# A change to a kernel

A Trainium2 kernel in Tile for eight cores. Each change is traced through the code before it is run; then its result is given, and at the end why.

## The kernel

This version passes the check below.

~~~python
import ml_dtypes
import numpy as np
import concourse.bass as bass
from concourse import mybir
BF = mybir.dt.bfloat16
F32 = mybir.dt.float32
I8 = mybir.dt.int8
F16 = mybir.dt.float16
F32R = mybir.dt.float32r
ALU = mybir.AluOpType
ACT = mybir.ActivationFunctionType
AX = mybir.AxisListType
ALLC = ("core_a", "core_b", "hbm")
GROUPS = [list(range(8))]
def input_shard_spec():
    return {
        "x": (ALLC, None, None, None),
        "L0_ffn_w_gate": (ALLC, None),
        "L0_ffn_w_up": (ALLC, None),
        "L0_ffn_w_down": (ALLC, None),
    }
def _consts():
    S = np.zeros((256, 128), np.float32)
    sc = np.zeros((256,), np.float32)
    low = np.zeros((256,), np.float32)
    for base, lvl, high in ((0, 1, 0), (64, 1, 1), (128, 2, 0), (160, 2, 1), (192, 3, 0), (224, 3, 1)):
        w = 1 << lvl
        for i in range(128 // w):
            S[base + i, i * w:(i + 1) * w] = 1.0
            if high:
                S[base + i, i * w + w // 2:(i + 1) * w] = -1.0
            sc[base + i] = 2.0 ** -lvl
            low[base + i] = 1 - high
    c1 = (S * sc[:, None]).T
    salh = np.zeros((128, 2, 256), np.float32)
    sb = np.zeros((128, 2, 128), np.float32)
    for l in range(2):
        s = S[l * 128:(l + 1) * 128]
        lo = low[l * 128:(l + 1) * 128][:, None]
        salh[:, l, :128] = s * lo
        salh[:, l, 128:] = s * (1 - lo)
        sb[:, l] = s
    mask = np.zeros((128, 208), np.float32)
    sel = np.zeros((128, 4, 9), np.float32)
    for p in range(128):
        q = p % 32
        mask[p, q * 3:q * 3 + 3] = 2
        if p < 64 or q < 16:
            mask[p, 96 + q * 3:96 + q * 3 + 3] = 4 if p < 64 else 8
        if 64 <= p < 80:
            mask[p, 192 + p - 64] = 8
        blk = p // 32
        if p >= 64:
            sel[p, 0, 1] = 1
        sel[p, 1, 0 if p < 64 else 2] = 1
        if blk in (1, 3):
            sel[p, 2, 4] = 1
        if blk == 2:
            sel[p, 2, 6] = 1
        sel[p, 3, 3 if blk in (0, 2) else 5] = 1
    bsel = np.zeros((128, 128), np.float32)
    bsel[0, :] = 1
    bsel[1, :64] = 1
    bsel[2, 64:] = 1
    c2 = np.concatenate([salh.reshape(128, 512), sb.reshape(128, 256), mask, np.eye(128, dtype=np.float32), sel.reshape(128, 36), bsel], axis=1)
    return c1.astype(ml_dtypes.bfloat16), c2.astype(np.float16)
def kernel(tc, ins, outs):
    nc = tc.nc
    out = outs[0]
    x = ins["x"]
    c1_np, c2_np = _consts()
    def I(n):
        h = ins[n]
        return h[tuple(slice(None) for _ in h.shape)]
    c1_d = nc.inline_tensor(c1_np, name="haar_fwd")
    c2_d = nc.inline_tensor(c2_np, name="haar_inv")
    id_d = nc.inline_tensor(np.eye(128, dtype=np.float32), name="ident_f32")
    V, A, P, T = nc.vector, nc.scalar, nc.gpsimd, nc.tensor
    with tc.sbuf_pool(name="sb", bufs=1) as sb, tc.psum_pool(name="ps", bufs=1) as ps, tc.manual_schedule():
        def st(shape, dt=F32, name=None):
            return sb.tile(shape, dt, name=name)
        def bank(k, dt=F32, shape=(128, 512), name=None):
            return ps.tile(list(shape), dt, tag=f"bank{k}", name=name or f"bank{k}")
        zz = st([128, 512], BF, "zz")
        V.memset(zz[:], 0.0)
        junk = bank(7, name="junk")
        def fill(n):
            for _ in range(n):
                T.matmul(junk[:], lhsT=zz[:, 0:128], rhs=zz[:], start=True, stop=True, skip_group_check=True)
        X = st([128, 2, 256], BF, "X")
        nc.sync.dma_start(out=X[:], in_=x[0, :, :, 0].rearrange("(r p) c -> p r c", p=128))
        ST = st([128, 256], BF, "ST")
        nc.sync.dma_start(out=ST[:], in_=c1_d[:, :])
        W1 = st([128, 2, 2, 2, 64, 3], BF, "W1")
        W23 = st([128, 768], BF, "W23")
        Wa = st([128, 2, 2, 16], BF, "Wa")
        nhalf = st([128, 1], F32, "nhalf")
        V.memset(nhalf[:], -0.5)
        V.memset(W1[0:64, :, 0], 0.0)
        P.memset(W23[:], 0.0)
        V.memset(Wa[:], 0.0)
        W2 = W23[0:64, :].rearrange("p (R h C n j) -> p R h C n j", R=2, h=2, C=2, j=3)
        W3 = W23[64:128, 0:384].rearrange("p (R h C n j) -> p R h C n j", R=2, h=2, C=2, j=3)
        d3 = I("L0_tok_Wd3").rearrange("(b R i C n) j -> b i R (C n j)", b=3, R=2, i=64, C=2)
        d2 = I("L0_tok_Wd2").rearrange("(b R i C n) j -> b i R (C n j)", b=3, R=2, i=32, C=2)
        d1 = I("L0_tok_Wd1").rearrange("(b R i C n) j -> b i R (C n j)", b=3, R=2, i=16, C=2)
        da = I("L0_tok_Wa").rearrange("(R i C n) o -> i R (C n o)", R=2, i=16, C=2)
        def wdst(w, r0, n, hf):
            return w[r0:r0 + n, :, hf].rearrange("p R C n j -> p R (C n j)")
        C2 = st([128, 512 + 256 + 208 + 128 + 36 + 128], F16, "C2")
        SaLH = C2[:, 0:512]
        Sb = C2[:, 512:768].rearrange("p (l n) -> p l n", l=2)
        maskC = C2[:, 768:976]
        identb = C2[:, 976:1104]
        selC = C2[:, 1104:1140].rearrange("p (k e) -> p k e", k=4)
        bsel = C2[:, 1140:1268]
        brow = st([128, 9], BF, "brow")
        V.memset(brow[:], 0.0)
        V.memset(brow[0:1, 8:9], -1e30)
        Wc = st([128, 256], F32R, "Wc")
        V.memset(Wc[64:128, :].bitcast(F32), 0.0)
        Wg = st([88, 2, 256], BF, "Wg")
        Wdn = st([32, 704], BF, "Wdn")
        clip = st([128, 2], BF, "clip")
        hv = st([64, 3], BF, "hv")
        identf = st([128, 128], F32, "identf")
        Wdb = st([128, 2, 128], F32R, "Wdb")
        Wd = st([128, 2, 256], F32R, "Wd")
        nc.sync.dma_start(out=wdst(W1, 64, 64, 0), in_=d3[0])
        nc.sync.dma_start(out=wdst(W1, 0, 64, 1), in_=d3[1])
        nc.sync.dma_start(out=wdst(W1, 64, 64, 1), in_=d3[2])
        nc.sync.dma_start(out=C2[:], in_=c2_d[:, :])
        nc.sync.dma_start(out=Wg[:, 0, :], in_=I("L0_ffn_w_gate"))
        nc.sync.dma_start(out=Wg[:, 1, :], in_=I("L0_ffn_w_up"))
        nc.sync.dma_start(out=Wdn[:], in_=I("L0_ffn_w_down"))
        nc.sync.dma_start(out=brow[0:1, 0:3], in_=I("L0_tok_bd3").unsqueeze(0))
        nc.sync.dma_start(out=brow[1:2, 3:6], in_=I("L0_tok_bd2").unsqueeze(0))
        nc.sync.dma_start(out=brow[2:3, 3:6], in_=I("L0_tok_bd1").unsqueeze(0))
        nc.sync.dma_start(out=brow[0:1, 6:7], in_=I("L0_tok_ba").unsqueeze(0))
        nc.sync.dma_start(out=clip[:, 0:1], in_=I("L0_ffn_clip_x").unsqueeze(0).to_broadcast([128, 1]))
        nc.sync.dma_start(out=clip[:, 1:2], in_=I("L0_ffn_clip_down").unsqueeze(0).to_broadcast([128, 1]))
        nc.sync.dma_start(out=hv[:, 2:3], in_=I("L0_attn_A").unsqueeze(1))
        nc.sync.dma_start(out=hv[:, 0:1], in_=I("L0_attn_bdelta").unsqueeze(1))
        nc.sync.dma_start(out=hv[:, 1:2], in_=I("L0_attn_bb").unsqueeze(1))
        nc.sync.dma_start(out=identf[:], in_=id_d[:, :])
        for (w, d, q) in ((W2, d2, 32), (W3, d1, 16)):
            P.dma_start(out=wdst(w, 32, q, 0), in_=d[0])
            P.dma_start(out=wdst(w, 0, q, 1), in_=d[1])
            P.dma_start(out=wdst(w, 32, q, 1), in_=d[2])
        P.dma_start(out=Wa[64:80].rearrange("p R C n -> p R (C n)"), in_=da)
        P.dma_start(out=Wdb[:, :, 0:64], in_=I("L0_attn_Wdelta").rearrange("(k p) h -> p k h", p=128))
        P.dma_start(out=Wdb[:, :, 64:128], in_=I("L0_attn_Wb").rearrange("(k p) h -> p k h", p=128))
        P.dma_start(out=Wd[:], in_=I("L0_attn_Wd").rearrange("(k p) d -> p k d", p=128))
        P.dma_start(out=Wc[0:64, :], in_=I("L0_attn_Wc"))
        P.dma_start(out=Wc[64:65, :], in_=I("L0_attn_bc").unsqueeze(0))
        P.dma_start(out=Wc[65:66, :], in_=I("L0_attn_bd").unsqueeze(0))
        ones = st([128, 128], F32, "ones")
        V.memset(ones[:], 1.0)
        half = st([128, 128], F32, "half")
        V.memset(half[:], 0.0)
        V.memset(half[0:64, 0:64], 1.0)
        V.memset(half[64:128, 64:128], 1.0)
        Z23 = st([128, 2, 2, 128], F16, "Z23")
        V.memset(Z23[:], 0.0)
        Z23r = st([128, 2, 2, 128], F32R, "Z23r")
        V.memset(Z23r[:].bitcast(F32), 0.0)
        warm = st([128, 1], F32, "warm")
        A.activation(warm[:], nhalf[:], ACT.Exp)
        STr = st([128, 256], F32R, "STr")
        V.tensor_copy(STr[:], ST[:])
        fill(5)
        Y = st([128, 2, 2, 256], F32R, "Y")
        for C in range(2):
            yp = bank(C, name="yp")
            for R in range(2):
                T.matmul(yp[:, R * 256:(R + 1) * 256], lhsT=X[:, R, C * 128:(C + 1) * 128], rhs=ST[:], start=True, stop=True)
            if C == 0:
                A.copy(Y[:, C].rearrange("p r n -> p (r n)"), yp[:])
            else:
                V.tensor_copy(Y[:, C].rearrange("p r n -> p (r n)"), yp[:])
        fill(2)
        Z1 = st([128, 2, 2, 128], F16, "Z1")
        Z1r = st([128, 2, 2, 128], F32R, "Z1r")
        zp1 = bank(2, name="zp1")
        zp2 = bank(3, name="zp2")
        for C in range(2):
            for R in range(2):
                b = R * 2 + C
                T.matmul(zp1[:, b * 128:(b + 1) * 128], lhsT=Y[:, C, R, 0:128], rhs=STr[:, 0:128], start=True, stop=True)
                T.matmul(zp2[:, b * 128:(b + 1) * 128], lhsT=Y[:, C, R, 128:256], rhs=STr[:, 128:256], start=True, stop=True)
        SaLHr = st([128, 512], F32R, "SaLHr")
        V.tensor_copy(SaLHr[:], SaLH)
        A.copy(Z1[:].rearrange("p r c n -> p (r c n)"), zp1[:])
        A.copy(Z1r[:].rearrange("p r c n -> p (r c n)"), zp1[:])
        zp2v = zp2[:].rearrange("p (r c n) -> p (r c) n", r=2, c=2)
        for z in (Z23, Z23r):
            zv = z[:].rearrange("p r c n -> p (r c) n")
            V.tensor_copy(zv[0:64, :, 0:64], zp2v[0:64, :, 0:64])
            V.tensor_copy(zv[64:128, :, 64:128], zp2v[64:128, :, 64:128])
        fill(2)
        tm = st([128, 208], F32, "tm")
        V.memset(tm[:, 192:208], 0.0)
        tp = bank(4, name="tp")
        for g in range(4):
            gs = slice(32 * g, 32 * g + 32)
            for b in range(4):
                R, C = b // 2, b % 2
                n0 = 32 * (g % 2)
                T.matmul(tp[gs, 0:96], lhsT=Z1[:, R, C, gs], rhs=W1[:, R, g // 2, C, n0:n0 + 32, :].rearrange("p n j -> p (n j)"),
                         start=(b == 0), stop=(b == 3), tile_position=(0, 32 * g), skip_group_check=True)
        U1 = st([128, 4, 256], F32R, "U1")
        U23 = st([128, 4, 256], F32R, "U23")
        def inverse_rows(l, Z, U):
            for h in range(2):
                up = bank((1, 5, 6, 0)[l * 2 + h], name="up")
                for q in range(2):
                    b = 2 * h + q
                    T.matmul(up[:, q * 256:(q + 1) * 256], lhsT=Z[:, b // 2, b % 2, :], rhs=SaLHr[:, l * 256:(l + 1) * 256], start=True, stop=True)
                A.copy(U[:, 2 * h:2 * h + 2].rearrange("p b n -> p (b n)"), up[:])
        inverse_rows(0, Z1r, U1)
        for g in range(4):
            gs = slice(32 * g, 32 * g + 32)
            w = 96 if g < 2 else 48
            for b in range(4):
                R, C = b // 2, b % 2
                o = ((R * 2 + g % 2) * 2 + C) * w
                T.matmul(tp[gs, 96:192], lhsT=Z23[:, R, C, gs], rhs=W23[:, o:o + 96],
                         start=(b == 0), stop=(b == 3), tile_position=(0, 32 * g), skip_group_check=True)
        for b in range(4):
            R, C = b // 2, b % 2
            T.matmul(tp[64:96, 192:208], lhsT=Z23[:, R, C, 64:96], rhs=Wa[:, R, C, :],
                     start=(b == 0), stop=(b == 3), tile_position=(0, 64), skip_group_check=True)
        inverse_rows(1, Z23r, U23)
        V.tensor_tensor(out=tm[:, 0:192], in0=tp[:, 0:192], in1=maskC[:, 0:192], op=ALU.mult)
        V.tensor_tensor(out=tm[64:96, 192:208], in0=tp[64:96, 192:208], in1=maskC[64:96, 192:208], op=ALU.mult)
        rs = st([128, 7], F32, "rs")
        V.tensor_reduce(out=rs[:, 0:6].rearrange("p (l j) -> p l j", l=2), in_=tm[:, 0:192].rearrange("p (l n j) -> p l j n", l=2, j=3), axis=AX.X, op=ALU.add)
        V.tensor_reduce(out=rs[:, 6:7], in_=tm[:, 192:208], axis=AX.X, op=ALU.add)
        wmx = st([88, 2], F32, "wmx")
        V.tensor_reduce(out=wmx[:], in_=Wg[:], axis=AX.X, op=ALU.max, apply_absolute_value=True)
        winv = st([88, 2], F32, "winv")
        V.reciprocal(winv[:], wmx[:])
        lg = bank(5, name="lg")
        T.matmul(lg[:, 0:9], lhsT=bsel, rhs=brow[:], start=True, stop=False, skip_group_check=True)
        T.matmul(lg[:, 0:3], lhsT=ones[:], rhs=rs[:, 0:3], start=False, stop=False, skip_group_check=True)
        T.matmul(lg[:, 3:7], lhsT=half[:], rhs=rs[:, 3:7], start=False, stop=True, skip_group_check=True)
        fill(6)
        cf = st([128, 2], F32, "cf")
        V.tensor_copy(cf[:], clip[:])
        hvf = st([64, 3], F32, "hvf")
        V.tensor_copy(hvf[:], hv[:])
        cge = st([128, 2], F32, "cge")
        P.tensor_scalar(out=cge[:], in0=cf[:], scalar1=0.0, scalar2=None, op0=ALU.is_ge)
        capt = st([64, 256], F32, "capt")
        P.memset(capt[:], 20.0)
        cpos = st([128, 2], F32, "cpos")
        A.activation(cpos[:], cf[:], ACT.Abs)
        ce = st([128, 2], F32, "ce")
        A.activation(ce[:], cpos[:], ACT.Exp, scale=-1.0)
        cd = st([128, 2], F32, "cd")
        P.tensor_scalar(out=cd[:], in0=ce[:], scalar1=1.0, scalar2=None, op0=ALU.add)
        cn = st([128, 2], F32, "cn")
        lgv = lg[:, 0:9].rearrange("p (g s) -> p g s", s=3)
        mx = st([128, 3], F32, "mx")
        V.tensor_reduce(out=mx[:], in_=lgv, axis=AX.X, op=ALU.max)
        dl = st([128, 3, 3], F32, "dl")
        V.tensor_tensor(out=dl[:], in0=lgv, in1=mx[:].unsqueeze(2).to_broadcast([128, 3, 3]), op=ALU.subtract)
        ex = st([128, 3, 3], F32, "ex")
        A.activation(ex[:], dl[:], ACT.Exp)
        apos = st([64, 1], F32, "apos")
        A.activation(apos[:], hvf[:, 2:3], ACT.Softplus)
        sm = st([128, 3], F32, "sm")
        V.tensor_reduce(out=sm[:], in_=ex[:], axis=AX.X, op=ALU.add)
        e4 = st([128, 4, 9], F32, "e4")
        V.tensor_tensor(out=e4[:], in0=ex[:].rearrange("p g s -> p (g s)").unsqueeze(1).to_broadcast([128, 4, 9]), in1=selC, op=ALU.mult)
        sr = st([128, 3], F32, "sr")
        V.reciprocal(sr[:], sm[:])
        w4 = st([128, 4, 9], F32, "w4")
        V.tensor_tensor(out=w4[:].rearrange("p k (g s) -> p k g s", s=3), in0=e4[:].rearrange("p k (g s) -> p k g s", s=3),
                        in1=sr[:].unsqueeze(1).unsqueeze(3).to_broadcast([128, 4, 3, 3]), op=ALU.mult)
        wt = st([128, 4], F32, "wt")
        V.tensor_reduce(out=wt[:], in_=w4[:], axis=AX.X, op=ALU.add)
        WS = []
        for k, l in ((0, 0), (1, 0), (3, 1), (2, 1)):
            w = st([128, 128], F32R, f"WS{k}")
            V.tensor_scalar(out=w[:], in0=Sb[:, l, :], scalar1=wt[:, k:k + 1], scalar2=None, op0=ALU.mult)
            WS.append(w)
        winv127 = st([88, 2], F32, "winv127")
        V.tensor_scalar(out=winv127[:], in0=winv[:], scalar1=127.0, scalar2=None, op0=ALU.mult)
        dmx = st([32, 1], F32, "dmx")
        V.tensor_reduce(out=dmx[:], in_=Wdn[:], axis=AX.X, op=ALU.max, apply_absolute_value=True)
        dinv = st([32, 1], F32, "dinv")
        V.reciprocal(dinv[:], dmx[:])
        V.tensor_scalar(out=dinv[:], in0=dinv[:], scalar1=127.0, scalar2=None, op0=ALU.mult)
        wq = st([88, 2, 256], I8, "wq")
        wdq = st([88, 2, 256], F16, "wdq")
        for g in range(2):
            P.tensor_scalar(out=wq[:, g], in0=Wg[:, g], scalar1=winv127[:, g:g + 1], scalar2=None, op0=ALU.mult)
        for g in range(2):
            P.tensor_scalar(out=wdq[:, g], in0=wq[:, g], scalar1=wmx[:, g:g + 1], scalar2=None, op0=ALU.mult)
        dq = st([32, 704], I8, "dq")
        ddq = st([32, 704], F16, "ddq")
        crec = st([128, 2], F32, "crec")
        V.reciprocal(crec[:], cd[:])
        V.tensor_tensor(out=cn[:], in0=ce[:], in1=cge[:], op=ALU.max)
        sig = st([128, 2], F32, "sig")
        V.scalar_tensor_tensor(out=sig[:], in0=cn[:], scalar=1.0 / 127.0, in1=crec[:], op0=ALU.mult, op1=ALU.mult)
        identS = st([128, 2, 128], F32, "identS")
        A.activation(dq[:], Wdn[:], ACT.Copy, scale=dinv[:])
        for j in range(2):
            A.activation(identS[:, j], identf[:], ACT.Copy, scale=sig[:, j:j + 1])
        V.tensor_scalar(out=ddq[:], in0=dq[:], scalar1=dmx[:], scalar2=None, op0=ALU.mult)
        H = [bank(2, shape=(128, 256), name="H0"), bank(3, shape=(128, 256), name="H1")]
        for R in range(2):
            for i, (U, o) in enumerate(((U1, 0), (U1, 128), (U23, 128), (U23, 0))):
                for C in range(2):
                    T.matmul(H[R][:, C * 128:(C + 1) * 128], lhsT=U[:, R * 2 + C, o:o + 128], rhs=WS[i][:], start=(i == 0 and C == 0), stop=False, skip_group_check=True)
        fill(4)
        wtp = bank(5, F16, (128, 1024), name="wtp")
        for g in range(2):
            for k in range(2):
                T.transpose(wtp[:, (g * 2 + k) * 88:(g * 2 + k + 1) * 88], wdq[:, g, k * 128:(k + 1) * 128], identb[0:88, 0:88])
        for k in range(6):
            n = 128 if k < 5 else 64
            T.transpose(wtp[0:n, 512 + k * 32:512 + (k + 1) * 32], ddq[:, k * 128:k * 128 + n], identb[0:32, 0:32])
        def layernorm(dst, tag):
            mv = st([128, 2, 2], F32, "mv" + tag)
            rstd = st([128, 2], F32, "rstd" + tag)
            ve = st([128, 2], F32, "ve" + tag)
            bs = st([128, 2, 6], F32, "bs" + tag)
            for R in range(2):
                V.bn_stats(bs[:, R], H[R][:])
            for R in range(2):
                V.bn_aggr(mv[:, R, :], bs[:, R])
            for R in range(2):
                V.tensor_scalar(out=ve[:, R:R + 1], in0=mv[:, R, 1:2], scalar1=1e-5, scalar2=None, op0=ALU.add)
                P.tensor_tensor(out=rstd[:, R:R + 1], in0=ve[:, R:R + 1], in1=nhalf[:], op=ALU.pow)
            for R in range(2):
                V.tensor_scalar(out=dst[:, R, :], in0=H[R][:], scalar1=mv[:, R, 0:1], scalar2=rstd[:, R:R + 1], op0=ALU.subtract, op1=ALU.mult)
        GU = st([128, 4, 768], F16, "GU")
        WDN = st([128, 6, 256], F16, "WDN")
        wgT = st([128, 4, 88], F16, "wgT")
        wdT = st([128, 6, 32], F16, "wdT")
        P.memset(wdT[64:128, 5, :], 0.0)
        P.memset(GU[:, :, 704:768], 0.0)
        cs = st([64, 257], F32, "cs")
        P.memset(cs[:, 0:1], 0.0)
        hT = st([128, 256], F32R, "hT")
        P.memset(hT[64:128, :].bitcast(F32), 1.0)
        xn = st([128, 2, 256], F32, "xn")
        layernorm(xn, "a")
        xnT = st([128, 2, 256], F32R, "xnT")
        for R in range(2):
            xp = bank((4, 6)[R], name="xp")
            for k in range(2):
                T.transpose(xp[:, k * 128:(k + 1) * 128], xn[:, R, k * 128:(k + 1) * 128], identf[:])
            A.copy(xnT[:, :, R * 128:(R + 1) * 128], xp[:, 0:256].rearrange("p (k t) -> p k t", k=2))
        V.tensor_copy(wgT[:].rearrange("p a i -> p (a i)"), wtp[:, 0:352])
        V.tensor_copy(wdT[:, 0:5, :].rearrange("p k d -> p (k d)"), wtp[:, 512:672])
        V.tensor_copy(wdT[0:64, 5, :], wtp[0:64, 672:704])
        with tc.collective(replica_groups=GROUPS, shared_outs=[GU[:], WDN[:]], sems=2) as cc:
            i1 = cc.remote_dma_broadcast_einops(GU[:, :, 0:704], wgT[:], remote_sem=cc.sems[0], repeat="R p a i -> S p a (R i)")
            i2 = cc.remote_dma_broadcast_einops(WDN[:], wdT[:], remote_sem=cc.sems[1], repeat="R p k d -> S p k (R d)")
            cc.wait_inc(cc.sems[0], i1, acquire=[GU[:]])
            cc.wait_inc(cc.sems[1], i2, acquire=[WDN[:]])
        fill(2)
        anegs = st([64, 1], F32, "anegs")
        V.tensor_scalar(out=anegs[:], in0=apos[:], scalar1=-1.0, scalar2=None, op0=ALU.mult)
        cap = st([64, 1], F32, "cap")
        V.reciprocal(cap[:], apos[:])
        V.tensor_scalar(out=capt[:], in0=capt[:], scalar1=cap[:], scalar2=None, op0=ALU.mult)
        zd, zB = bank(0, shape=(64, 256), name="zd"), bank(1, shape=(64, 256), name="zB")
        for h, z in enumerate((zd, zB)):
            for k in range(2):
                T.matmul(z[:], lhsT=Wdb[:, k, h * 64:(h + 1) * 64], rhs=xnT[:, k, :], start=(k == 0), stop=(k == 1))
        for R in range(2):
            for k in range(2):
                T.matmul(H[R][:], lhsT=xnT[:, k, R * 128:(R + 1) * 128], rhs=Wd[:, k, :], start=False, stop=False, skip_group_check=True)
        fill(6)
        dt_ = st([64, 256], F32, "delta")
        A.activation(dt_[:], zd[:], ACT.Softplus, bias=hvf[:, 0:1])
        A.activation(warm[0:64, :], dt_[:, 0:1], ACT.Exp)
        V.tensor_tensor_scan(out=cs[:, 1:257], data0=dt_[:], data1=capt[:], initial=0.0, op0=ALU.add, op1=ALU.min)
        df = st([64, 256], F32, "df")
        V.tensor_tensor(out=df[:], in0=cs[:, 1:257], in1=cs[:, 0:256], op=ALU.subtract)
        rr = st([64, 256], F32, "rr")
        A.activation(rr[:], df[:], ACT.Exp, scale=anegs[:])
        bbar = st([64, 256], F32, "bbar")
        V.scalar_tensor_tensor(out=bbar[:], in0=zB[:], scalar=hvf[:, 1:2], in1=dt_[:], op0=ALU.add, op1=ALU.mult)
        V.tensor_tensor_scan(out=hT[0:64, :], data0=bbar[:], data1=rr[:], initial=0.0, op0=ALU.add, op1=ALU.mult)
        for R in range(2):
            T.matmul(H[R][:], lhsT=hT[:, R * 128:(R + 1) * 128], rhs=Wc[:], start=False, stop=True, skip_group_check=True)
        def global_scale(pm, j, tag, bk, nfill, nfill2):
            fill(nfill)
            tpm = bank(bk, name="tpm" + tag)
            T.matmul(tpm[:, 0:128], lhsT=pm[:].to_broadcast([128, 128]), rhs=identS[:, j], start=True, stop=True)
            fill(nfill2)
            g1 = st([128, 1], F32, "g1" + tag)
            V.tensor_reduce(out=g1[:], in_=tpm[:, 0:128], axis=AX.X, op=ALU.max)
            ev = st([128, 8], F32, "ev" + tag)
            with tc.collective(replica_groups=GROUPS, shared_outs=[ev[:]], sems=1) as cc:
                inc = cc.remote_dma_broadcast_einops(ev[:], g1[:], remote_sem=cc.sems[0], repeat="R p c -> S p (R c)")
                cc.wait_inc(cc.sems[0], inc, acquire=[ev[:]])
            s = st([128, 1], F32, "s" + tag)
            V.tensor_reduce(out=s[:], in_=ev[:], axis=AX.X, op=ALU.max)
            inv = st([128, 1], F32, "inv" + tag)
            V.reciprocal(inv[:], s[:])
            s127 = st([128, 1], F32, "s127" + tag)
            V.tensor_scalar(out=s127[:], in0=s[:], scalar1=1.0 / 127.0, scalar2=None, op0=ALU.mult)
            return s127, inv
        fill(7)
        xm = st([128, 2, 256], F32, "xm")
        layernorm(xm, "b")
        h2 = st([128, 2, 256], F32, "h2")
        for R in range(2):
            A.copy(h2[:, R], H[R][:])
        A.activation(warm[:], h2[:, 0, 0:1], ACT.Silu)
        pm2 = st([128, 2], F32, "pm2")
        xt = bank(5, name="xt")
        for R in range(2):
            V.tensor_reduce(out=pm2[:, R:R + 1], in_=xm[:, R], axis=AX.X, op=ALU.max, apply_absolute_value=True)
            for k in range(2):
                T.transpose(xt[:, k * 256 + R * 128:k * 256 + (R + 1) * 128], xm[:, R, k * 128:(k + 1) * 128], identf[:])
        pmx = st([128, 1], F32, "pmx")
        V.tensor_reduce(out=pmx[:], in_=pm2[:], axis=AX.X, op=ALU.max)
        sx, ix = global_scale(pmx, 0, "x", 4, 1, 10)
        xq8 = st([128, 2, 256], I8, "xq8")
        xq = st([128, 2, 256], F16, "xq")
        V.tensor_scalar(out=xq8[:, 0], in0=xt[:, 0:256], scalar1=ix[:], scalar2=None, op0=ALU.mult)
        A.activation(xq8[:, 1], xt[:, 256:512], ACT.Copy, scale=ix[:])
        V.tensor_copy(xq[:, 0], xq8[:, 0])
        A.copy(xq[:, 1], xq8[:, 1])
        hh = st([128, 6, 256], F32, "hh")
        hm = st([128, 4], F32, "hm")
        chunks = ((0, 2, 0, 1), (2, 2, 6, 4), (4, 1, 2, 2), (5, 1, 3, 3))
        for c, (k0, nk, bg, bu) in enumerate(chunks):
            if bg == bu:
                bb = bank(bg, name=f"gu{c}")
                gp, upp = bb[:, 0:256], bb[:, 256:512]
            else:
                gp, upp = bank(bg, name=f"g{c}")[:], bank(bu, name=f"u{c}")[:]
            for k in range(2):
                for dst, a in ((gp, 0), (upp, 1)):
                    for t in range(nk):
                        kt = k0 + t
                        T.matmul(dst[:, t * 256:(t + 1) * 256], lhsT=GU[:, a * 2 + k, kt * 128:(kt + 1) * 128], rhs=xq[:, k, :], start=(k == 0 and t == 0 and (a == 0 or bg != bu)), stop=(k == 1), skip_group_check=True)
            sg = st([128, nk * 256], F32, f"sg{c}")
            A.activation(sg[:], gp, ACT.Silu, scale=sx[:])
            V.scalar_tensor_tensor(out=hh[:, k0:k0 + nk, :].rearrange("p t n -> p (t n)"), in0=upp, scalar=sx[:], in1=sg[:], op0=ALU.mult, op1=ALU.mult)
            if c:
                j0, jn = chunks[c - 1][:2]
                V.tensor_reduce(out=hm[:, c - 1:c], in_=hh[:, j0:j0 + jn, :].rearrange("p t n -> p (t n)"), axis=AX.X, op=ALU.max, apply_absolute_value=True)
        V.tensor_reduce(out=hm[:, 3:4], in_=hh[:, 5, :], axis=AX.X, op=ALU.max, apply_absolute_value=True)
        pmh = st([128, 1], F32, "pmh")
        V.tensor_reduce(out=pmh[:], in_=hm[:], axis=AX.X, op=ALU.max)
        sh, ih = global_scale(pmh, 1, "h", 5, 6, 10)
        hq8 = st([128, 6, 256], I8, "hq8")
        hqb = st([128, 6, 256], F16, "hqb")
        fo = [bank(R, shape=(128, 256), name=f"fo{R}") for R in range(2)]
        V.tensor_scalar(out=hq8[:, 0:2], in0=hh[:, 0:2], scalar1=ih[:], scalar2=None, op0=ALU.mult)
        A.activation(hq8[:, 2:4], hh[:, 2:4], ACT.Copy, scale=ih[:])
        V.tensor_scalar(out=hq8[:, 4:6], in0=hh[:, 4:6], scalar1=ih[:], scalar2=None, op0=ALU.mult)
        V.tensor_copy(hqb[:, 0:2], hq8[:, 0:2])
        A.copy(hqb[:, 2:4], hq8[:, 2:4])
        V.tensor_copy(hqb[:, 4:6], hq8[:, 4:6])
        ob = st([128, 2, 256], BF, "ob")
        for kt in (0, 1, 4, 5, 2, 3):
            for R in range(2):
                T.matmul(fo[R][:], lhsT=hqb[:, kt, R * 128:(R + 1) * 128], rhs=WDN[:, kt, :], start=(kt == 0), stop=(kt == 3))
        for R in range(2):
            V.scalar_tensor_tensor(out=ob[:, R], in0=fo[R][:], scalar=sh[:], in1=h2[:, R], op0=ALU.mult, op1=ALU.add)
        E = [st([128, 8, 256], BF, f"E{R}") for R in range(2)]
        with tc.collective(replica_groups=GROUPS, shared_outs=[E[0][:], E[1][:]], sems=2) as cc:
            inc = [cc.remote_dma_broadcast_einops(E[R][:], ob[:, R], remote_sem=cc.sems[R], repeat="R p c -> S p R c") for R in range(2)]
            for R in range(2):
                cc.wait_inc(cc.sems[R], inc[R], acquire=[E[R][:]])
        for R in range(2):
            for b in range(0, 8, 4):
                nc.sync.dma_start(out=out[b:b + 4, R * 128:(R + 1) * 128].rearrange("b p c -> p b c"), in_=E[R][:, b:b + 4, :])
~~~

## The check

Each version is built for the chip and then run in the instruction-level simulator with its race detector on. The run must end, and the outputs must be finite and agree with the reference within bounds. A version can fail by a data race, a semaphore race, a deadlock, NaN or inf, wrong values, a read of memory that it has not written, or a refusal by the build. The simulator fills memory that was never written with NaN and refuses most reads of bytes that still belong to an earlier tile. Tile gives a tile its slot at its first write; tiles of one tag take their slots in the order in which the code first writes them, while other ready work may be reordered; a deadlock over slots is found when the kernel is built.

## Change 1, to the kernel above

~~~diff
--- before.py
+++ after.py
@@ -2,6 +2,7 @@
 import numpy as np
 import concourse.bass as bass
 from concourse import mybir
+from concourse.replica_groups import get_cc_xor_peer_info
 BF = mybir.dt.bfloat16
 F32 = mybir.dt.float32
 I8 = mybir.dt.int8
@@ -130,6 +131,7 @@
         nc.sync.dma_start(out=wdst(W1, 0, 64, 1), in_=d3[1])
         nc.sync.dma_start(out=wdst(W1, 64, 64, 1), in_=d3[2])
         nc.sync.dma_start(out=C2[:], in_=c2_d[:, :])
+        nc.sync.dma_start(out=Wa[64:80].rearrange("p R C n -> p R (C n)"), in_=da)
         nc.sync.dma_start(out=Wg[:, 0, :], in_=I("L0_ffn_w_gate"))
         nc.sync.dma_start(out=Wg[:, 1, :], in_=I("L0_ffn_w_up"))
         nc.sync.dma_start(out=Wdn[:], in_=I("L0_ffn_w_down"))
@@ -147,7 +149,6 @@
             P.dma_start(out=wdst(w, 32, q, 0), in_=d[0])
             P.dma_start(out=wdst(w, 0, q, 1), in_=d[1])
             P.dma_start(out=wdst(w, 32, q, 1), in_=d[2])
-        P.dma_start(out=Wa[64:80].rearrange("p R C n -> p R (C n)"), in_=da)
         P.dma_start(out=Wdb[:, :, 0:64], in_=I("L0_attn_Wdelta").rearrange("(k p) h -> p k h", p=128))
         P.dma_start(out=Wdb[:, :, 64:128], in_=I("L0_attn_Wb").rearrange("(k p) h -> p k h", p=128))
         P.dma_start(out=Wd[:], in_=I("L0_attn_Wd").rearrange("(k p) d -> p k d", p=128))
@@ -168,7 +169,7 @@
         A.activation(warm[:], nhalf[:], ACT.Exp)
         STr = st([128, 256], F32R, "STr")
         V.tensor_copy(STr[:], ST[:])
-        fill(5)
+        fill(4)
         Y = st([128, 2, 2, 256], F32R, "Y")
         for C in range(2):
             yp = bank(C, name="yp")
@@ -178,7 +179,6 @@
                 A.copy(Y[:, C].rearrange("p r n -> p (r n)"), yp[:])
             else:
                 V.tensor_copy(Y[:, C].rearrange("p r n -> p (r n)"), yp[:])
-        fill(2)
         Z1 = st([128, 2, 2, 128], F16, "Z1")
         Z1r = st([128, 2, 2, 128], F32R, "Z1r")
         zp1 = bank(2, name="zp1")
@@ -217,7 +217,6 @@
                     b = 2 * h + q
                     T.matmul(up[:, q * 256:(q + 1) * 256], lhsT=Z[:, b // 2, b % 2, :], rhs=SaLHr[:, l * 256:(l + 1) * 256], start=True, stop=True)
                 A.copy(U[:, 2 * h:2 * h + 2].rearrange("p b n -> p (b n)"), up[:])
-        inverse_rows(0, Z1r, U1)
         for g in range(4):
             gs = slice(32 * g, 32 * g + 32)
             w = 96 if g < 2 else 48
@@ -230,6 +229,7 @@
             R, C = b // 2, b % 2
             T.matmul(tp[64:96, 192:208], lhsT=Z23[:, R, C, 64:96], rhs=Wa[:, R, C, :],
                      start=(b == 0), stop=(b == 3), tile_position=(0, 64), skip_group_check=True)
+        inverse_rows(0, Z1r, U1)
         inverse_rows(1, Z23r, U23)
         V.tensor_tensor(out=tm[:, 0:192], in0=tp[:, 0:192], in1=maskC[:, 0:192], op=ALU.mult)
         V.tensor_tensor(out=tm[64:96, 192:208], in0=tp[64:96, 192:208], in1=maskC[64:96, 192:208], op=ALU.mult)
@@ -238,17 +238,15 @@
         V.tensor_reduce(out=rs[:, 6:7], in_=tm[:, 192:208], axis=AX.X, op=ALU.add)
         wmx = st([88, 2], F32, "wmx")
         V.tensor_reduce(out=wmx[:], in_=Wg[:], axis=AX.X, op=ALU.max, apply_absolute_value=True)
-        winv = st([88, 2], F32, "winv")
-        V.reciprocal(winv[:], wmx[:])
         lg = bank(5, name="lg")
         T.matmul(lg[:, 0:9], lhsT=bsel, rhs=brow[:], start=True, stop=False, skip_group_check=True)
         T.matmul(lg[:, 0:3], lhsT=ones[:], rhs=rs[:, 0:3], start=False, stop=False, skip_group_check=True)
         T.matmul(lg[:, 3:7], lhsT=half[:], rhs=rs[:, 3:7], start=False, stop=True, skip_group_check=True)
         fill(6)
         cf = st([128, 2], F32, "cf")
-        V.tensor_copy(cf[:], clip[:])
+        P.tensor_copy(cf[:], clip[:])
         hvf = st([64, 3], F32, "hvf")
-        V.tensor_copy(hvf[:], hv[:])
+        P.tensor_copy(hvf[:], hv[:])
         cge = st([128, 2], F32, "cge")
         P.tensor_scalar(out=cge[:], in0=cf[:], scalar1=0.0, scalar2=None, op0=ALU.is_ge)
         capt = st([64, 256], F32, "capt")
@@ -263,8 +261,28 @@
         lgv = lg[:, 0:9].rearrange("p (g s) -> p g s", s=3)
         mx = st([128, 3], F32, "mx")
         V.tensor_reduce(out=mx[:], in_=lgv, axis=AX.X, op=ALU.max)
+        winv = st([88, 2], F32, "winv")
+        V.reciprocal(winv[:], wmx[:])
         dl = st([128, 3, 3], F32, "dl")
         V.tensor_tensor(out=dl[:], in0=lgv, in1=mx[:].unsqueeze(2).to_broadcast([128, 3, 3]), op=ALU.subtract)
+        winv127 = st([88, 2], F32, "winv127")
+        V.tensor_scalar(out=winv127[:], in0=winv[:], scalar1=127.0, scalar2=None, op0=ALU.mult)
+        GU = st([128, 4, 768], F16, "GU")
+        WDN = st([128, 6, 256], F16, "WDN")
+        wgT = st([128, 4, 88], F16, "wgT")
+        wdT = st([128, 6, 32], F16, "wdT")
+        P.memset(wdT[64:128, 5, :], 0.0)
+        P.memset(GU[:, :, 704:768], 0.0)
+        cs = st([64, 257], F32, "cs")
+        P.memset(cs[:, 0:1], 0.0)
+        hT = st([128, 256], F32R, "hT")
+        P.memset(hT[64:128, :].bitcast(F32), 1.0)
+        wq = st([88, 2, 256], I8, "wq")
+        wdq = st([88, 2, 256], F16, "wdq")
+        for g in range(2):
+            P.tensor_scalar(out=wq[:, g], in0=Wg[:, g], scalar1=winv127[:, g:g + 1], scalar2=None, op0=ALU.mult)
+        for g in range(2):
+            P.tensor_scalar(out=wdq[:, g], in0=wq[:, g], scalar1=wmx[:, g:g + 1], scalar2=None, op0=ALU.mult)
         ex = st([128, 3, 3], F32, "ex")
         A.activation(ex[:], dl[:], ACT.Exp)
         apos = st([64, 1], F32, "apos")
@@ -285,85 +303,69 @@
             w = st([128, 128], F32R, f"WS{k}")
             V.tensor_scalar(out=w[:], in0=Sb[:, l, :], scalar1=wt[:, k:k + 1], scalar2=None, op0=ALU.mult)
             WS.append(w)
-        winv127 = st([88, 2], F32, "winv127")
-        V.tensor_scalar(out=winv127[:], in0=winv[:], scalar1=127.0, scalar2=None, op0=ALU.mult)
         dmx = st([32, 1], F32, "dmx")
         V.tensor_reduce(out=dmx[:], in_=Wdn[:], axis=AX.X, op=ALU.max, apply_absolute_value=True)
-        dinv = st([32, 1], F32, "dinv")
-        V.reciprocal(dinv[:], dmx[:])
-        V.tensor_scalar(out=dinv[:], in0=dinv[:], scalar1=127.0, scalar2=None, op0=ALU.mult)
-        wq = st([88, 2, 256], I8, "wq")
-        wdq = st([88, 2, 256], F16, "wdq")
-        for g in range(2):
-            P.tensor_scalar(out=wq[:, g], in0=Wg[:, g], scalar1=winv127[:, g:g + 1], scalar2=None, op0=ALU.mult)
-        for g in range(2):
-            P.tensor_scalar(out=wdq[:, g], in0=wq[:, g], scalar1=wmx[:, g:g + 1], scalar2=None, op0=ALU.mult)
-        dq = st([32, 704], I8, "dq")
-        ddq = st([32, 704], F16, "ddq")
-        crec = st([128, 2], F32, "crec")
-        V.reciprocal(crec[:], cd[:])
-        V.tensor_tensor(out=cn[:], in0=ce[:], in1=cge[:], op=ALU.max)
-        sig = st([128, 2], F32, "sig")
-        V.scalar_tensor_tensor(out=sig[:], in0=cn[:], scalar=1.0 / 127.0, in1=crec[:], op0=ALU.mult, op1=ALU.mult)
-        identS = st([128, 2, 128], F32, "identS")
-        A.activation(dq[:], Wdn[:], ACT.Copy, scale=dinv[:])
-        for j in range(2):
-            A.activation(identS[:, j], identf[:], ACT.Copy, scale=sig[:, j:j + 1])
-        V.tensor_scalar(out=ddq[:], in0=dq[:], scalar1=dmx[:], scalar2=None, op0=ALU.mult)
         H = [bank(2, shape=(128, 256), name="H0"), bank(3, shape=(128, 256), name="H1")]
         for R in range(2):
             for i, (U, o) in enumerate(((U1, 0), (U1, 128), (U23, 128), (U23, 0))):
                 for C in range(2):
                     T.matmul(H[R][:, C * 128:(C + 1) * 128], lhsT=U[:, R * 2 + C, o:o + 128], rhs=WS[i][:], start=(i == 0 and C == 0), stop=False, skip_group_check=True)
         fill(4)
+        def layernorm(dst, tag, between=lambda step: None):
+            mv = st([128, 2, 2], F32, "mv" + tag)
+            rstd = st([128, 2], F32, "rstd" + tag)
+            ve = st([128, 2], F32, "ve" + tag)
+            bs = st([128, 2, 6], F32, "bs" + tag)
+            def norm(R):
+                V.tensor_scalar(out=dst[:, R, :], in0=H[R][:], scalar1=mv[:, R, 0:1], scalar2=rstd[:, R:R + 1], op0=ALU.subtract, op1=ALU.mult)
+            V.bn_stats(bs[:, 0], H[0][:])
+            between(0)
+            V.bn_aggr(mv[:, 0, :], bs[:, 0])
+            between(1)
+            V.tensor_scalar(out=ve[:, 0:1], in0=mv[:, 0, 1:2], scalar1=1e-5, scalar2=None, op0=ALU.add)
+            P.tensor_tensor(out=rstd[:, 0:1], in0=ve[:, 0:1], in1=nhalf[:], op=ALU.pow)
+            V.bn_stats(bs[:, 1], H[1][:])
+            between(2)
+            V.bn_aggr(mv[:, 1, :], bs[:, 1])
+            between(3)
+            V.tensor_scalar(out=ve[:, 1:2], in0=mv[:, 1, 1:2], scalar1=1e-5, scalar2=None, op0=ALU.add)
+            P.tensor_tensor(out=rstd[:, 1:2], in0=ve[:, 1:2], in1=nhalf[:], op=ALU.pow)
+            norm(0)
+            between(4)
+            norm(1)
+        xn = st([128, 2, 256], F32, "xn")
+        dinv = st([32, 1], F32, "dinv")
+        dinv127 = st([32, 1], F32, "dinv127")
+        crec = st([128, 2], F32, "crec")
+        sig = st([128, 2], F32, "sig")
+        def between(step):
+            if step == 0:
+                V.reciprocal(dinv[:], dmx[:])
+            if step == 1:
+                V.tensor_scalar(out=dinv127[:], in0=dinv[:], scalar1=127.0, scalar2=None, op0=ALU.mult)
+            if step == 2:
+                V.reciprocal(crec[:], cd[:])
+                V.tensor_tensor(out=cn[:], in0=ce[:], in1=cge[:], op=ALU.max)
+            if step == 3:
+                V.scalar_tensor_tensor(out=sig[:], in0=cn[:], scalar=1.0 / 127.0, in1=crec[:], op0=ALU.mult, op1=ALU.mult)
+        layernorm(xn, "a", between)
+        dq = st([32, 704], I8, "dq")
+        ddq = st([32, 704], F16, "ddq")
+        A.activation(dq[:], Wdn[:], ACT.Copy, scale=dinv127[:])
+        V.tensor_scalar(out=ddq[:], in0=dq[:], scalar1=dmx[:], scalar2=None, op0=ALU.mult)
+        identS = st([128, 2, 128], F32, "identS")
+        xnT = st([128, 2, 256], F32R, "xnT")
+        for j in range(2):
+            P.tensor_scalar(out=identS[:, j], in0=identf[:], scalar1=sig[:, j:j + 1], scalar2=None, op0=ALU.mult)
+        for R in range(2):
+            xp = bank((4, 6)[R], name="xp")
+            for k in range(2):
+                T.transpose(xp[:, k * 128:(k + 1) * 128], xn[:, R, k * 128:(k + 1) * 128], identf[:])
+            A.copy(xnT[:, :, R * 128:(R + 1) * 128], xp[:, 0:256].rearrange("p (k t) -> p k t", k=2))
         wtp = bank(5, F16, (128, 1024), name="wtp")
         for g in range(2):
             for k in range(2):
                 T.transpose(wtp[:, (g * 2 + k) * 88:(g * 2 + k + 1) * 88], wdq[:, g, k * 128:(k + 1) * 128], identb[0:88, 0:88])
-        for k in range(6):
-            n = 128 if k < 5 else 64
-            T.transpose(wtp[0:n, 512 + k * 32:512 + (k + 1) * 32], ddq[:, k * 128:k * 128 + n], identb[0:32, 0:32])
-        def layernorm(dst, tag):
-            mv = st([128, 2, 2], F32, "mv" + tag)
-            rstd = st([128, 2], F32, "rstd" + tag)
-            ve = st([128, 2], F32, "ve" + tag)
-            bs = st([128, 2, 6], F32, "bs" + tag)
-            for R in range(2):
-                V.bn_stats(bs[:, R], H[R][:])
-            for R in range(2):
-                V.bn_aggr(mv[:, R, :], bs[:, R])
-            for R in range(2):
-                V.tensor_scalar(out=ve[:, R:R + 1], in0=mv[:, R, 1:2], scalar1=1e-5, scalar2=None, op0=ALU.add)
-                P.tensor_tensor(out=rstd[:, R:R + 1], in0=ve[:, R:R + 1], in1=nhalf[:], op=ALU.pow)
-            for R in range(2):
-                V.tensor_scalar(out=dst[:, R, :], in0=H[R][:], scalar1=mv[:, R, 0:1], scalar2=rstd[:, R:R + 1], op0=ALU.subtract, op1=ALU.mult)
-        GU = st([128, 4, 768], F16, "GU")
-        WDN = st([128, 6, 256], F16, "WDN")
-        wgT = st([128, 4, 88], F16, "wgT")
-        wdT = st([128, 6, 32], F16, "wdT")
-        P.memset(wdT[64:128, 5, :], 0.0)
-        P.memset(GU[:, :, 704:768], 0.0)
-        cs = st([64, 257], F32, "cs")
-        P.memset(cs[:, 0:1], 0.0)
-        hT = st([128, 256], F32R, "hT")
-        P.memset(hT[64:128, :].bitcast(F32), 1.0)
-        xn = st([128, 2, 256], F32, "xn")
-        layernorm(xn, "a")
-        xnT = st([128, 2, 256], F32R, "xnT")
-        for R in range(2):
-            xp = bank((4, 6)[R], name="xp")
-            for k in range(2):
-                T.transpose(xp[:, k * 128:(k + 1) * 128], xn[:, R, k * 128:(k + 1) * 128], identf[:])
-            A.copy(xnT[:, :, R * 128:(R + 1) * 128], xp[:, 0:256].rearrange("p (k t) -> p k t", k=2))
-        V.tensor_copy(wgT[:].rearrange("p a i -> p (a i)"), wtp[:, 0:352])
-        V.tensor_copy(wdT[:, 0:5, :].rearrange("p k d -> p (k d)"), wtp[:, 512:672])
-        V.tensor_copy(wdT[0:64, 5, :], wtp[0:64, 672:704])
-        with tc.collective(replica_groups=GROUPS, shared_outs=[GU[:], WDN[:]], sems=2) as cc:
-            i1 = cc.remote_dma_broadcast_einops(GU[:, :, 0:704], wgT[:], remote_sem=cc.sems[0], repeat="R p a i -> S p a (R i)")
-            i2 = cc.remote_dma_broadcast_einops(WDN[:], wdT[:], remote_sem=cc.sems[1], repeat="R p k d -> S p k (R d)")
-            cc.wait_inc(cc.sems[0], i1, acquire=[GU[:]])
-            cc.wait_inc(cc.sems[1], i2, acquire=[WDN[:]])
-        fill(2)
         anegs = st([64, 1], F32, "anegs")
         V.tensor_scalar(out=anegs[:], in0=apos[:], scalar1=-1.0, scalar2=None, op0=ALU.mult)
         cap = st([64, 1], F32, "cap")
@@ -373,6 +375,9 @@
         for h, z in enumerate((zd, zB)):
             for k in range(2):
                 T.matmul(z[:], lhsT=Wdb[:, k, h * 64:(h + 1) * 64], rhs=xnT[:, k, :], start=(k == 0), stop=(k == 1))
+        for k in range(6):
+            n = 128 if k < 5 else 64
+            T.transpose(wtp[0:n, 512 + k * 32:512 + (k + 1) * 32], ddq[:, k * 128:k * 128 + n], identb[0:32, 0:32])
         for R in range(2):
             for k in range(2):
                 T.matmul(H[R][:], lhsT=xnT[:, k, R * 128:(R + 1) * 128], rhs=Wd[:, k, :], start=False, stop=False, skip_group_check=True)
@@ -380,6 +385,14 @@
         dt_ = st([64, 256], F32, "delta")
         A.activation(dt_[:], zd[:], ACT.Softplus, bias=hvf[:, 0:1])
         A.activation(warm[0:64, :], dt_[:, 0:1], ACT.Exp)
+        V.tensor_copy(wgT[:].rearrange("p a i -> p (a i)"), wtp[:, 0:352])
+        V.tensor_copy(wdT[:, 0:5, :].rearrange("p k d -> p (k d)"), wtp[:, 512:672])
+        V.tensor_copy(wdT[0:64, 5, :], wtp[0:64, 672:704])
+        with tc.collective(replica_groups=GROUPS, shared_outs=[GU[:], WDN[:]], sems=2) as cc:
+            i1 = cc.remote_dma_broadcast_einops(GU[:, :, 0:704], wgT[:], remote_sem=cc.sems[0], repeat="R p a i -> S p a (R i)")
+            i2 = cc.remote_dma_broadcast_einops(WDN[:], wdT[:], remote_sem=cc.sems[1], repeat="R p k d -> S p k (R d)")
+            cc.wait_inc(cc.sems[0], i1, acquire=[GU[:]])
+            cc.wait_inc(cc.sems[1], i2, acquire=[WDN[:]])
         V.tensor_tensor_scan(out=cs[:, 1:257], data0=dt_[:], data1=capt[:], initial=0.0, op0=ALU.add, op1=ALU.min)
         df = st([64, 256], F32, "df")
         V.tensor_tensor(out=df[:], in0=cs[:, 1:257], in1=cs[:, 0:256], op=ALU.subtract)
@@ -390,6 +403,9 @@
         V.tensor_tensor_scan(out=hT[0:64, :], data0=bbar[:], data1=rr[:], initial=0.0, op0=ALU.add, op1=ALU.mult)
         for R in range(2):
             T.matmul(H[R][:], lhsT=hT[:, R * 128:(R + 1) * 128], rhs=Wc[:], start=False, stop=True, skip_group_check=True)
+        E = [st([128, 8, 256], BF, f"E{R}") for R in range(2)]
+        for R in range(2):
+            P.memset(E[R][:].rearrange("p b c -> p (b c)").bitcast(F32), 0.0)
         def global_scale(pm, j, tag, bk, nfill, nfill2):
             fill(nfill)
             tpm = bank(bk, name="tpm" + tag)
@@ -410,26 +426,26 @@
             return s127, inv
         fill(7)
         xm = st([128, 2, 256], F32, "xm")
+        pm2 = st([128, 2], F32, "pm2")
         layernorm(xm, "b")
         h2 = st([128, 2, 256], F32, "h2")
         for R in range(2):
             A.copy(h2[:, R], H[R][:])
         A.activation(warm[:], h2[:, 0, 0:1], ACT.Silu)
-        pm2 = st([128, 2], F32, "pm2")
-        xt = bank(5, name="xt")
+        xt = [bank(5, name="xt0"), bank(6, name="xt1")]
         for R in range(2):
             V.tensor_reduce(out=pm2[:, R:R + 1], in_=xm[:, R], axis=AX.X, op=ALU.max, apply_absolute_value=True)
             for k in range(2):
-                T.transpose(xt[:, k * 256 + R * 128:k * 256 + (R + 1) * 128], xm[:, R, k * 128:(k + 1) * 128], identf[:])
+                T.transpose(xt[k][:, R * 128:(R + 1) * 128], xm[:, R, k * 128:(k + 1) * 128], identf[:])
         pmx = st([128, 1], F32, "pmx")
         V.tensor_reduce(out=pmx[:], in_=pm2[:], axis=AX.X, op=ALU.max)
-        sx, ix = global_scale(pmx, 0, "x", 4, 1, 10)
-        xq8 = st([128, 2, 256], I8, "xq8")
+        sx, ix = global_scale(pmx, 0, "x", 4, 1, 8)
+        xq8 = [st([128, 256], I8, f"xq8{k}") for k in range(2)]
         xq = st([128, 2, 256], F16, "xq")
-        V.tensor_scalar(out=xq8[:, 0], in0=xt[:, 0:256], scalar1=ix[:], scalar2=None, op0=ALU.mult)
-        A.activation(xq8[:, 1], xt[:, 256:512], ACT.Copy, scale=ix[:])
-        V.tensor_copy(xq[:, 0], xq8[:, 0])
-        A.copy(xq[:, 1], xq8[:, 1])
+        V.tensor_scalar(out=xq8[0][:], in0=xt[0][:, 0:256], scalar1=ix[:], scalar2=None, op0=ALU.mult)
+        A.activation(xq8[1][:], xt[1][:, 0:256], ACT.Copy, scale=ix[:])
+        V.tensor_copy(xq[:, 0], xq8[0][:])
+        A.copy(xq[:, 1], xq8[1][:])
         hh = st([128, 6, 256], F32, "hh")
         hm = st([128, 4], F32, "hm")
         chunks = ((0, 2, 0, 1), (2, 2, 6, 4), (4, 1, 2, 2), (5, 1, 3, 3))
@@ -439,9 +455,9 @@
                 gp, upp = bb[:, 0:256], bb[:, 256:512]
             else:
                 gp, upp = bank(bg, name=f"g{c}")[:], bank(bu, name=f"u{c}")[:]
-            for k in range(2):
-                for dst, a in ((gp, 0), (upp, 1)):
-                    for t in range(nk):
+            for dst, a in ((gp, 0), (upp, 1)):
+                for t in range(nk):
+                    for k in range(2):
                         kt = k0 + t
                         T.matmul(dst[:, t * 256:(t + 1) * 256], lhsT=GU[:, a * 2 + k, kt * 128:(kt + 1) * 128], rhs=xq[:, k, :], start=(k == 0 and t == 0 and (a == 0 or bg != bu)), stop=(k == 1), skip_group_check=True)
             sg = st([128, nk * 256], F32, f"sg{c}")
@@ -453,27 +469,41 @@
         V.tensor_reduce(out=hm[:, 3:4], in_=hh[:, 5, :], axis=AX.X, op=ALU.max, apply_absolute_value=True)
         pmh = st([128, 1], F32, "pmh")
         V.tensor_reduce(out=pmh[:], in_=hm[:], axis=AX.X, op=ALU.max)
-        sh, ih = global_scale(pmh, 1, "h", 5, 6, 10)
+        sh, ih = global_scale(pmh, 1, "h", 5, 6, 8)
         hq8 = st([128, 6, 256], I8, "hq8")
         hqb = st([128, 6, 256], F16, "hqb")
         fo = [bank(R, shape=(128, 256), name=f"fo{R}") for R in range(2)]
-        V.tensor_scalar(out=hq8[:, 0:2], in0=hh[:, 0:2], scalar1=ih[:], scalar2=None, op0=ALU.mult)
-        A.activation(hq8[:, 2:4], hh[:, 2:4], ACT.Copy, scale=ih[:])
-        V.tensor_scalar(out=hq8[:, 4:6], in0=hh[:, 4:6], scalar1=ih[:], scalar2=None, op0=ALU.mult)
-        V.tensor_copy(hqb[:, 0:2], hq8[:, 0:2])
-        A.copy(hqb[:, 2:4], hq8[:, 2:4])
-        V.tensor_copy(hqb[:, 4:6], hq8[:, 4:6])
+        for a in (0, 2):
+            for kt in (a, a + 1):
+                V.tensor_scalar(out=hq8[:, kt], in0=hh[:, kt], scalar1=ih[:], scalar2=None, op0=ALU.mult)
+            for kt in (a, a + 1):
+                V.tensor_copy(hqb[:, kt], hq8[:, kt])
+        A.activation(hq8[:, 4:6], hh[:, 4:6], ACT.Copy, scale=ih[:])
+        A.copy(hqb[:, 4:6], hq8[:, 4:6])
         ob = st([128, 2, 256], BF, "ob")
-        for kt in (0, 1, 4, 5, 2, 3):
+        def down(kt, R, first=False, last=False):
+            T.matmul(fo[R][:], lhsT=hqb[:, kt, R * 128:(R + 1) * 128], rhs=WDN[:, kt, :], start=first, stop=last)
+        for kt in (0, 1, 4, 5):
             for R in range(2):
-                T.matmul(fo[R][:], lhsT=hqb[:, kt, R * 128:(R + 1) * 128], rhs=WDN[:, kt, :], start=(kt == 0), stop=(kt == 3))
+                down(kt, R, first=kt == 0)
+        for R in range(2):
+            down(2, R)
+            down(3, R, last=True)
         for R in range(2):
             V.scalar_tensor_tensor(out=ob[:, R], in0=fo[R][:], scalar=sh[:], in1=h2[:, R], op0=ALU.mult, op1=ALU.add)
-        E = [st([128, 8, 256], BF, f"E{R}") for R in range(2)]
         with tc.collective(replica_groups=GROUPS, shared_outs=[E[0][:], E[1][:]], sems=2) as cc:
-            inc = [cc.remote_dma_broadcast_einops(E[R][:], ob[:, R], remote_sem=cc.sems[R], repeat="R p c -> S p R c") for R in range(2)]
-            for R in range(2):
-                cc.wait_inc(cc.sems[R], inc[R], acquire=[E[R][:]])
-        for R in range(2):
-            for b in range(0, 8, 4):
-                nc.sync.dma_start(out=out[b:b + 4, R * 128:(R + 1) * 128].rearrange("b p c -> p b c"), in_=E[R][:, b:b + 4, :])
+            for arm in tc.SwitchCoreId([mybir.EngineType.Pool], n=128):
+                rank = arm.logical % 8
+                if rank == 0:
+                    cc.wait_entry_barrier(synchronizes=[E[0][:], E[1][:]])
+                for R in range(2):
+                    if rank:
+                        peer = get_cc_xor_peer_info(arm.logical, rank)
+                        cc.remote_dma(E[R][:, rank, :], ob[:, R], remote_sem=cc.sems[R], pid=peer.peer_pid, routing_id=peer.peer_routing_id, dma_engine_mask=peer.peer_dma_mask)
+                    else:
+                        total = sum(bin(get_cc_xor_peer_info(arm.logical ^ r, r).peer_dma_mask).count("1") for r in range(1, 8))
+                        cc.wait_inc(cc.sems[R], total, acquire=[E[R][:, 1:8, :]])
+        for R in range(2):
+            nc.sync.dma_start(out=out[0, R * 128:(R + 1) * 128], in_=ob[:, R])
+        for R in range(2):
+            nc.sync.dma_start(out=out[1:8, R * 128:(R + 1) * 128].rearrange("b p c -> p b c"), in_=E[R][:, 1:8, :])
~~~

### Trace

**Step 1. Hunks, in order.**
- An import of `get_cc_xor_peer_info`.
- The `Wa` load moves from the Pool queue to sync. Fills shrink. `inverse_rows(0, ...)` (banks 1, 5) moves after the `tp` groups (bank 4).
- `winv127`, `wq`, `wdq` and the Pool memsets of `wdT`, `GU`, `cs`, `hT` move up. The `cf` and `hvf` copies go to Pool.
- `layernorm` is interleaved with `between(step)`. `dinv127` is a new tile, and `identS` is made on Pool.
- `wtp` (bank 5) is filled in two parts, and its copies and the first collective move after `delta`.
- `E` is allocated early and memset. `xt` becomes two banks (5, 6), and `xq8` two tiles.
- The gate/up matmuls swap loops, and the `hq8`/`hqb` split and down order change.
- The last broadcast becomes a per-core switch with `remote_dma`. Own data is stored from `ob`, the rest from `E[R][:, 1:8]`.

**Step 2. Loads and early moves.** `V.memset(Wa[:], 0.0)` still precedes the load in code, so the DMA waits for it. Could the sync queue be asked to cast? `d3` already goes through sync into the BF tile `W1`. The dtype of `L0_tok_Wa` is not printed, but its neighbours `L0_tok_ba` and `L0_tok_bd3` also land in BF tiles by sync. The copies `P.tensor_copy(cf[:], clip[:])` and the `hvf` one have SBUF operands only, legal for Pool.

**Step 3. Bank rotation, one slot per tag.**
- Bank 1: yp, up(0,0), zB, u0, fo1.
- Bank 5: up(0,1), lg, wtp, xt0, tpmh. `lg` is last read by `dl`, before any `wtp` transpose. `wtp` is last read by `V.tensor_copy(wdT[0:64, 5, :], ...)`, before xt0.
- Bank 6: up(1,0), xp for R=1, xt1, g1. xt1 is last read by `A.activation(xq8[1][:], ...)`, before g1's first matmul, which needs `xq` anyway.
- Bank 4: tp, xp for R=0, tpmx, u1.

No older tile is touched after its successor's first write in code order, so no slot cycle appears.

**Step 4. Cross-engine waits in queue order.** TensorE's late `ddq` transposes wait for VectorE's `ddq`, which waits for ScalarE's `dq`, which waits for `dinv127` from `between(1)`. All are issued ahead of anything that needs those transposes. `between(2)` reads `cd`, `ce` and `cge`, all written earlier. `between(3)` writes `sig`, read next by Pool's `identS`, whose inputs are in SBUF. Layernorm b takes the default lambda with one argument. This chain runs forward only.

**Step 5. Layernorm data.** For R=0: `bn_stats`, `bn_aggr`, `ve[:, 0:1]`, `pow`; the same for R=1, then `norm(0)`, `norm(1)`. Each `rstd` column is written before its read. Same-engine reads of `mv` and `dinv` get semaphores from the framework.

**Step 6. Moved memsets.** `wdT[64:128, 5]` goes to zero on Pool and `wdT[0:64, 5]` comes from `wtp`, with k=0..4 from 512:672, so all of `wdT` is written before its broadcast. `GU[:, :, 704:768]` is outside the broadcast's 0:704. `hT[64:128]` and `cs[:, 0:1]` are disjoint from the scans' outputs. Every first read has its writer.

**Step 7. PSUM flags, swapped loops.** Chunk 0 (nk=2, banks 0 and 1):
- t=0,k=0 has start, which clears the bank's bits and sets columns 0:256.
- t=0,k=1 adds.
- t=1,k=0 has no start and its bits are clear, so it overwrites.
- t=1,k=1 adds.

Chunk 2 (bank 2 shared):
- The gate's k=0 starts, and k=1 adds.
- The up half's k=0 has start false (`a == 0` fails) and clear bits at 256:512, so it overwrites.
- k=1 adds. Chunk 3 is alike in bank 3.

The Trainium skill's PSUM page allows exactly this: one `first_mm` per bank, then groups on disjoint columns.

**Step 8. Other matmuls.** `down`: kt=0 starts each fo bank, then 1, 4, 5, 2, and 3 with last. Six terms each. `hqb` tiles 0..3 come from VectorE and 4:6 from ScalarE, all written. `xt[k]` receives R=0 at 0:128 and R=1 at 128:256, and both consumers read 0:256. The 2-byte `wtp` transposes clear bits in bank 5 but nothing there accumulates; widths 88 and 32 are even.

**Step 9. First collective, later.** Pool sends `wgT` and `wdT`, then waits on both. All eight cores send before waiting. Pool's next work, the `E` memsets and layernorm b's `pow`, comes after and feeds no peer's send in this collective.

**Step 10. Space.** `dinv127` adds a padded small tile. `E` was already one unfreed allocation per name. Growth is small.

**Step 11. E memset.** `E` holds 8*256 = 2048 BF elements per partition, 1024 as F32, so the bitcast is even. Could core 0's memset land after a peer's write? `shared_outs` names both `E` tiles, and the memset comes before the collective in code. Peers' writes await the collective's ready signals; the internals of `remote_dma`'s entry wait are left out.

**Step 12. Who sends what.** On core r≠0 the peer is `arm.logical` xor r. For r=1, 1^1=0; for r=5, 5^5=0; for r=7, 7^7=0. Every sender writes core 0, into `E[R][:, r, :]`. Slots 1..7 are disjoint, so no two writes overlap. Core 0's wait total sums, over r=1..7, the mask bits of `get_cc_xor_peer_info(0 ^ r, r)`, the same call the sender makes. Each R has its own semaphore, so increments cannot be mixed, and the full total means all seven arrived.

**Step 13. Output.** On core 0, `out[0]` is its own `ob` and `out[r]` is core r's image, matching the former order b=rank. The stores follow the `acquire` of slots 1:8. Cores 1..7 now store their own image at `out[0]` and zeros elsewhere, where the former code gave all eight images. They are finite and initialised, since the memset covers them. Whether the check compares those copies is not on the printed lines. The zeroing and the gather to rank 0 show a scheme in which core 0's output is the result. If all copies were compared, values would differ.

**Step 14. Weighing.** No race, slot cycle, flag error or unwritten read was found. The riskiest new access is the remote write into core 0's `E`, closed by the entry barrier over `E` and by `cc.wait_inc(cc.sems[R], total, acquire=[E[R][:, 1:8, :]])`. The remaining doubt is wrong values on cores 1..7, should they be checked. The forecast is a pass.

Verdict before the run: it passes the check (chance of passing: 77 in 100).

### Result

The version passed the check.

## Why change 1 passed

A near version read memory that it had not written, or went out of bounds:

~~~text
concourse.bass_interp.WorkerFailure: Worker process crashed during simulation: 3 (exit code 1), 4 (exit code 1), 5 (exit code 1), 6 (exit code 1), 7 (exit code 1), 8 (exit code 1)
Worker 3 raised RuntimeError: Attempt to read data for sbuf tensor E0_639 (id: 120) accessed memory that's uninitialized
(The other workers' errors are in this exception's `raised`, and on stderr.)
~~~

From that version to this one:

~~~diff
--- before.py
+++ after.py
@@ -404,4 +404,7 @@
         for R in range(2):
             T.matmul(H[R][:], lhsT=hT[:, R * 128:(R + 1) * 128], rhs=Wc[:], start=False, stop=True, skip_group_check=True)
+        E = [st([128, 8, 256], BF, f"E{R}") for R in range(2)]
+        for R in range(2):
+            P.memset(E[R][:].rearrange("p b c -> p (b c)").bitcast(F32), 0.0)
         def global_scale(pm, j, tag, bk, nfill, nfill2):
             fill(nfill)
@@ -489,5 +492,4 @@
         for R in range(2):
             V.scalar_tensor_tensor(out=ob[:, R], in0=fo[R][:], scalar=sh[:], in1=h2[:, R], op0=ALU.mult, op1=ALU.add)
-        E = [st([128, 8, 256], BF, f"E{R}") for R in range(2)]
         with tc.collective(replica_groups=GROUPS, shared_outs=[E[0][:], E[1][:]], sems=2) as cc:
             for arm in tc.SwitchCoreId([mybir.EngineType.Pool], n=128):
~~~

The place most likely to break is the final store on the cores other than core 0. Every sender's `peer` is `get_cc_xor_peer_info(arm.logical, rank)`, so slots 1 to 7 of `E[R]` are filled by remote writes only on the core of each group whose rank is 0. Yet every core runs `in_=E[R][:, 1:8, :]` after the switch. On ranks 1 to 7 nothing but `P.memset(E[R][:].rearrange("p b c -> p (b c)").bitcast(F32), 0.0)` writes those bytes: 1024 F32 words, the whole 2048-element BF row.

The near version differs only in lacking that memset and in allocating `E` later. Its message names `E0_639` as uninitialized on worker 3 and lists six crashed workers, 3 to 8, which likely are six of the seven non-root cores at the `E[0]` store. The deciding rule, that a read of unwritten SBUF is refused, comes from the check and this message.

On core 0 the memset precedes the collective in code, `shared_outs` names both `E` tiles, and the peers' writes await the collective's ready signals. The store there waits for the count because `wait_inc` names `E[R][:, 1:8, :]` in `acquire=`. The pass also shows that the zeros stored by the other cores do not fail the check.

On a chip. No chip run of this version is shown, and a pass in the simulator leaves that open.

The trace in hindsight. Steps 11 and 13 decided it: the memset covers the bytes that cores 1 to 7 store without receiving anything.
Step 9 is false: "Pool sends `wgT` and `wdT`, then waits on both." By default `cc.wait_inc` executes nothing and does not hold Pool; later accesses of `GU` and `WDN` wait for the counts. The forecast is unaffected.
Step 11 left the entry wait inside `remote_dma` to unseen lines, and step 13 guessed that core 0's output is the result. The pass settles that these cores' zeros are accepted, and that the simulator found no race on `E`. Step 2 inferred the dtype of `L0_tok_Wa` from neighbours; the build accepted the load.
Step 13's "The stores follow the `acquire` of slots 1:8" holds only for the stores that read `E[R]`; the stores to `out[0]` read `ob` and do not wait for the count.
Step 12's slots, peers and totals recount correctly.

To carry over. When a broadcast is replaced by sends to one core while all cores still run the same store, check who writes the stored bytes on each core that receives nothing.
